# A change to a kernel

A Trainium2 kernel in Tile for eight cores. Each change is traced through the code before it is run; then its result is given, and at the end why.

## The inputs

From the reference program:

~~~python
kernel_name = 'mk_conv_seq_d1_conv_nhwc256_f00ea6'
~~~

The reference program's inputs, by name, type and shape, before any split over the cores:

~~~text
x: bfloat16 [16, 64, 64, 256]
L0_conv_qkv_w: bfloat16 [256, 768]
L0_conv_qkv_b: bfloat16 [768]
L0_conv_proj_w: bfloat16 [256, 256]
L0_conv_proj_b: bfloat16 [256]
L0_conv_n1_w: bfloat16 [256]
L0_conv_n1_b: bfloat16 [256]
L0_conv_n2_w: bfloat16 [256]
L0_conv_n2_b: bfloat16 [256]
L0_conv_mlp_w1: bfloat16 [256, 512]
L0_conv_mlp_b1: bfloat16 [512]
L0_conv_mlp_w2: bfloat16 [512, 256]
L0_conv_mlp_b2: bfloat16 [256]
~~~

## The kernel

This version passes the check below.

~~~python
import numpy as np
import concourse.bass as bass
import concourse.tile as tile
from concourse import mybir
from concourse.libnrt import ArmIdentity
from concourse.kernels.custom_comms.operand import get_peer_info
BF = mybir.dt.bfloat16
F32 = mybir.dt.float32
U16 = mybir.dt.uint16
ACT = mybir.ActivationFunctionType
ALU = mybir.AluOpType
POOL = mybir.EngineType.Pool
SP = mybir.EngineType.SP
NARM = 512
Q0 = [0, 10, 19, 28, 37, 46, 55]
QN = [10, 9, 9, 9, 9, 9, 9]
K0 = [0, 9, 18, 27, 36, 45, 53]
GROUPS = [[0, 1, 2, 3], [4, 5, 6]]
STYPE = [0, 1, 1, 1, 1, 1, 2]
SCALE = 32 ** -0.5
BIG = -30000.0
def input_shard_spec():
    return {"x": (("core_a", "core_b", "hbm"), None, None, None)}
def _rel(s, i):
    return min(max(i - 1, 0), 61) - K0[s]
def _mask_tables():
    left = np.zeros((128, 128), np.float32)
    for r in range(9):
        for a in range(11):
            for b in range(11):
                if not (r <= a <= r + 2):
                    left[r, a * 11 + b] = BIG
                if not (r <= b <= r + 2):
                    left[9 + r, a * 11 + b] = BIG
    offs = {}
    cols = []
    o = 0
    for ty, s in ((0, 0), (1, 1), (2, 6)):
        for gi, g in enumerate(GROUPS):
            offs[(ty, gi)] = o
            for blk in g:
                for i in range(Q0[s], Q0[s] + QN[s]):
                    for j in range(Q0[blk], Q0[blk] + QN[blk]):
                        v = np.zeros(32, np.float32)
                        v[_rel(s, i)] = 1.0
                        v[9 + _rel(blk, j)] = 1.0
                        cols.append(v)
                        o += 1
    right = np.stack(cols, axis=1)
    l4 = np.zeros((128, 128), np.float32)
    r4 = np.zeros((128, o), np.float32)
    for g in range(4):
        l4[32 * g:32 * g + 32] = left[:32]
        r4[32 * g:32 * g + 32] = right
    return l4, r4, offs, o
def kernel(tc, ins, outs):
    nc = tc.nc
    I = {k.replace("L0_conv_", ""): v for k, v in ins.items()}
    x2d = I["x"].rearrange("b h w c -> (b h w) c")
    out2d = outs[0].rearrange("b h w c -> (b h w) c")
    l4, r4, moffs, mtot = _mask_tables()
    l4_d = nc.inline_tensor(l4, name="mask_left")
    r4_d = nc.inline_tensor(r4, name="mask_right")
    eye_d = nc.inline_tensor(np.eye(128, dtype=np.float32), name="eye128")
    log2pa = {}
    for k in range(NARM):
        a = ArmIdentity(k, n=NARM)
        log2pa[(a.node_id_4, a.logical)] = a.pa
    from contextlib import ExitStack
    es = ExitStack()
    with es:
        sb = lambda name, bufs: es.enter_context(tc.sbuf_pool(name=name, bufs=bufs))
        cp = sb("const", 1)
        xp = sb("xp", 2)
        hp = sb("hp", 2)
        ap = sb("ap", 1)
        qkp = sb("qkp", 2)
        vp = sb("vp", 2)
        pp = sb("pp", 2)
        rp = sb("rp", 2)
        tp = sb("tp", 2)
        gp = sb("gp", 2)
        op = sb("op", 2)
        sp = sb("sp", 2)
        psS = es.enter_context(tc.psum_pool(name="psS", bufs=1))
        psO = es.enter_context(tc.psum_pool(name="psO", bufs=1))
        psW = es.enter_context(tc.psum_pool(name="psW", bufs=2))
        xT = [xp.tile([128, 2, 4096], BF, name=f"xT{i}", tag="xT") for i in range(2)]
        def load(img):
            for j in range(4):
                nc.sync.dma_start_transpose(
                    xT[img][:, :, j * 1024:(j + 1) * 1024],
                    x2d[img * 4096 + j * 1024: img * 4096 + (j + 1) * 1024, :],
                )
        def const(shape, dt, name):
            return cp.tile(shape, dt, name=name)
        wqkv_raw = const([128, 2, 768], BF, "wqkv_raw")
        wqkv = const([128, 2, 768], BF, "wqkv")
        wp = const([128, 2, 256], BF, "wp")
        w1_raw = const([128, 2, 512], BF, "w1_raw")
        w1 = const([128, 2, 512], BF, "w1")
        w2 = const([128, 4, 256], BF, "w2")
        vecs = const([128, 18], BF, "vecs")
        vecf = const([128, 18], F32, "vecf")
        b2b = const([128, 2, 256], BF, "b2b")
        ident = const([128, 128], BF, "ident")
        ml = const([128, 128], BF, "ml")
        mr = const([128, mtot], BF, "mr")
        ones = const([128, 32], BF, "ones")
        half = const([128, 1], F32, "half")
        qkb = const([128, 4], F32, "qkb")
        pbe = const([128, 2], F32, "pbe")
        b1e = const([128, 4], F32, "b1e")
        vbb = const([128, 2], BF, "vbb")
        load(0)
        nc.scalar.dma_start(wqkv_raw[:], I["qkv_w"].rearrange("(k p) m -> p k m", p=128))
        nc.scalar.dma_start(wp[:], I["proj_w"].rearrange("(k p) m -> p k m", p=128))
        nc.scalar.dma_start(w1_raw[:], I["mlp_w1"].rearrange("(k p) m -> p k m", p=128))
        nc.scalar.dma_start(w2[:], I["mlp_w2"].rearrange("(k p) m -> p k m", p=128))
        with nc.allow_non_contiguous_dma("small vectors"):
            for nm, c, n in (("n1_w", 0, 2), ("n1_b", 2, 2), ("n2_w", 4, 2), ("n2_b", 6, 2), ("qkv_b", 8, 6), ("proj_b", 14, 2)):
                nc.scalar.dma_start(vecs[:, c:c + n], I[nm].rearrange("(m p) -> p m", p=128))
            b1c = const([128, 4], BF, "b1c")
            nc.scalar.dma_start(b1c[:], I["mlp_b1"].rearrange("(m p) -> p m", p=128))
            for t in range(2):
                nc.scalar.dma_start(b2b[:, t, :], I["mlp_b2"][:].partition_broadcast(128))
        nc.gpsimd.dma_start(ident[:], eye_d[:])
        nc.gpsimd.dma_start(ml[:], l4_d[:])
        nc.gpsimd.dma_start(mr[:], r4_d[:])
        nc.vector.memset(ones[:], 1.0)
        nc.vector.memset(half[:], 0.5)
        nc.vector.tensor_copy(vecf[:, 0:16], vecs[:, 0:16])
        for k in range(2):
            nc.vector.tensor_scalar(wqkv[:, k, :], wqkv_raw[:, k, :], vecf[:, k:k + 1], None, op0=ALU.mult)
            nc.vector.tensor_scalar(w1[:, k, :], w1_raw[:, k, :], vecf[:, 4 + k:5 + k], None, op0=ALU.mult)
        for m in range(6):
            pb = psW.tile([128, 512], F32, name="pw", tag="w")
            for k in range(2):
                nc.tensor.matmul(pb[:, 0:1], wqkv_raw[:, k, m * 128:(m + 1) * 128], vecs[:, 2 + k:3 + k], start=(k == 0), stop=(k == 1))
            if m < 4:
                nc.vector.tensor_tensor(qkb[:, m:m + 1], pb[:, 0:1], vecf[:, 8 + m:9 + m], op=ALU.add)
            else:
                nc.vector.tensor_tensor(vbb[:, m - 4:m - 3], pb[:, 0:1], vecf[:, 8 + m:9 + m], op=ALU.add)
        for m in range(2):
            pb = psW.tile([128, 512], F32, name="pw", tag="w")
            for k in range(2):
                nc.tensor.matmul(pb[:, 0:1], wp[:, k, m * 128:(m + 1) * 128], vbb[:, k:k + 1], start=(k == 0), stop=(k == 1))
            nc.vector.tensor_tensor(pbe[:, m:m + 1], pb[:, 0:1], vecf[:, 14 + m:15 + m], op=ALU.add)
        for m in range(4):
            pb = psW.tile([128, 512], F32, name="pw", tag="w")
            for k in range(2):
                nc.tensor.matmul(pb[:, 0:1], w1_raw[:, k, m * 128:(m + 1) * 128], vecs[:, 6 + k:7 + k], start=(k == 0), stop=(k == 1))
            nc.vector.tensor_tensor(b1e[:, m:m + 1], pb[:, 0:1], b1c[:, m:m + 1], op=ALU.add)
        def asinh(dst, src, t0, n):
            x = src[:, :, t0:t0 + n]
            u = tp.tile([128, 2, 512], F32, name="u", tag="u")
            L = tp.tile([128, 2, 512], BF, name="L", tag="L")
            sg = tp.tile([128, 2, 512], BF, name="sg", tag="sg")
            uu = u[:, :, :n]
            nc.scalar.activation(uu, x, ACT.Square)
            nc.vector.tensor_scalar(uu, uu, 1.0, None, op0=ALU.add)
            nc.gpsimd.tensor_tensor(uu, uu, half[:, 0:1].unsqueeze(2).to_broadcast([128, 2, n]), op=ALU.pow)
            nc.vector.tensor_scalar(sg[:, :, :n].bitcast(U16), x.bitcast(U16), 0x7FFF, None, op0=ALU.bitwise_and)
            nc.vector.tensor_tensor(uu, sg[:, :, :n], uu, op=ALU.add)
            nc.scalar.activation(L[:, :, :n], uu, ACT.Ln)
            sg = tp.tile([128, 2, 512], BF, name="sg2", tag="sg2")
            nc.vector.tensor_scalar(sg[:, :, :n].bitcast(U16), x.bitcast(U16), 0x8000, 0x3F80, op0=ALU.bitwise_and, op1=ALU.bitwise_or)
            nc.gpsimd.tensor_tensor(dst[:, :, t0:t0 + n], L[:, :, :n], sg[:, :, :n], op=ALU.mult)
        def qkv(h1, s):
            Kt = qkp.tile([128, 2, 7, 121], BF, name="Kt", tag="K")
            Qt = qkp.tile([128, 2, 640], BF, name="Qt", tag="Q")
            Vt = vp.tile([128, 7, 256], BF, name="Vt", tag="V")
            Wt = qkp.tile([128, 2, 7, 121], BF, name="Wt", tag="W")
            h1v = h1[:].rearrange("p k (r c) -> p k r c", c=64)
            for k in range(2):
                for b in range(7):
                    nc.gpsimd.tensor_copy(Wt[:, k, b, :].rearrange("p (r c) -> p r c", c=11),
                                          h1v[:, k, K0[s]:K0[s] + 11, K0[b]:K0[b] + 11])
            nq = QN[s] * 64
            hn = nq // 2
            for hh in range(2):
                for b0, nb in ((0, 4), (4, 3)):
                    ps = psW.tile([128, 512], F32, name="pw", tag="w")
                    for k in range(2):
                        nc.tensor.matmul(ps[:, :nb * 121], wqkv[:, k, (2 + hh) * 128:(3 + hh) * 128],
                                         Wt[:, k, b0:b0 + nb, :].rearrange("p b t -> p (b t)"), start=(k == 0), stop=(k == 1))
                    nc.vector.tensor_scalar(Kt[:, hh, b0:b0 + nb, :].rearrange("p b t -> p (b t)"), ps[:, :nb * 121], qkb[:, 2 + hh:3 + hh], None, op0=ALU.add)
                for j in range(2):
                    ps = psW.tile([128, 512], F32, name="pw", tag="w")
                    t0 = Q0[s] * 64 + j * hn
                    for k in range(2):
                        nc.tensor.matmul(ps[:, :hn], wqkv[:, k, hh * 128:(hh + 1) * 128], h1[:, k, t0:t0 + hn], start=(k == 0), stop=(k == 1))
                    nc.vector.tensor_scalar(Qt[:, hh, j * hn:(j + 1) * hn], ps[:, :hn], qkb[:, hh:hh + 1], None, op0=ALU.add)
            for b0 in range(0, 7, 2):
                nb = min(2, 7 - b0)
                ps = psW.tile([128, 512], F32, name="pw", tag="w")
                for b in range(nb):
                    for k in range(2):
                        nc.tensor.matmul(ps[:121, b * 256:(b + 1) * 256], Wt[:, k, b0 + b, :], wqkv[:, k, 512:768], start=(k == 0), stop=(k == 1))
                nc.vector.tensor_copy(Vt[:121, b0:b0 + nb, :], ps[:121, :nb * 256].rearrange("p (b c) -> p b c", b=nb))
            return Qt, Kt, Vt
        def attn(A, s, QKV):
            Qt, Kt, Vt = QKV
            nr = QN[s]
            Qv = Qt[:].rearrange("p h (r c) -> p h r c", c=64)
            Av = A[:].rearrange("p h (r c) -> p h r c", c=64)
            for gi, grp in enumerate(GROUPS):
                offs = {}
                o = 0
                for b in grp:
                    offs[b] = o
                    o += nr * QN[b]
                n = o
                mo = moffs[(STYPE[s], gi)]
                for hh in range(2):
                    S = psS.tile([128, 4, 512], F32, name="S", tag="S")
                    for g in range(4):
                        nc.tensor.matmul(S[:121, g, :n], ml[32 * g:32 * g + 18, :121], mr[32 * g:32 * g + 18, mo:mo + n],
                                         start=True, stop=False, tile_position=(32 * g, 0))
                    for b in grp:
                        w = QN[b]
                        for g in range(4):
                            nc.tensor.matmul(S[:121, g, offs[b]:offs[b] + nr * w],
                                             Kt[32 * g:32 * g + 32, hh, b, :],
                                             Qv[32 * g:32 * g + 32, hh, 0:nr, Q0[b]:Q0[b] + w],
                                             start=False, stop=(b == grp[-1]), tile_position=(32 * g, 0))
                    P = pp.tile([128, 4, 370], BF, name="P", tag="P")
                    nc.scalar.activation(P[:121, :, :n], S[:121, :, :n], ACT.Exp, scale=SCALE)
                    O = psO.tile([128, 512], F32, name="O", tag="O")
                    D = psO.tile([128, 512], F32, name="D", tag="D")
                    for g in range(4):
                        nc.tensor.matmul(D[32 * g:32 * g + 32, :n], ones[:121, :32], P[:121, g, :n],
                                         start=True, stop=True, tile_position=(0, 32 * g))
                    for b in grp:
                        w = QN[b]
                        for g in range(4):
                            nc.tensor.matmul(O[32 * g:32 * g + 32, offs[b]:offs[b] + nr * w],
                                             Vt[:121, b, hh * 128 + 32 * g:hh * 128 + 32 * g + 32],
                                             P[:121, g, offs[b]:offs[b] + nr * w],
                                             start=True, stop=True, tile_position=(0, 32 * g))
                    r = rp.tile([128, 370], F32, name="r", tag="r")
                    nc.scalar.activation(r[:, :n], D[:, :n], ACT.Ln)
                    nc.scalar.activation(r[:, :n], r[:, :n], ACT.Exp, scale=-1.0)
                    lo = 0
                    if gi == 0:
                        lo = nr * 10
                        nc.vector.tensor_tensor(Av[:, hh, Q0[s]:Q0[s] + nr, 0:10],
                                                O[:, :lo].rearrange("p (r c) -> p r c", c=10),
                                                r[:, :lo].rearrange("p (r c) -> p r c", c=10), op=ALU.mult)
                    c0 = 10 if gi == 0 else 37
                    nc.vector.tensor_tensor(
                        Av[:, hh, Q0[s]:Q0[s] + nr, c0:c0 + 27].rearrange("p r (b c) -> p b r c", c=9),
                        O[:, lo:n].rearrange("p (b r c) -> p b r c", b=3, c=9),
                        r[:, lo:n].rearrange("p (b r c) -> p b r c", b=3, c=9), op=ALU.mult)
        def proj(A, xt, t0):
            for m in range(2):
                ps = psW.tile([128, 512], F32, name="pw", tag="w")
                for hh in range(2):
                    nc.tensor.matmul(ps[:], wp[:, hh, m * 128:(m + 1) * 128], A[:, hh, t0:t0 + 512], start=(hh == 0), stop=(hh == 1))
                nc.vector.scalar_tensor_tensor(xt[:, m, t0:t0 + 512], ps[:], pbe[:, m:m + 1], xt[:, m, t0:t0 + 512], op0=ALU.add, op1=ALU.add)
        def mlp(img, h2, xt, t0):
            G = gp.tile([128, 4, 512], BF, name="G", tag="G")
            S = psS.tile([128, 4, 512], F32, name="S", tag="S")
            for m in range(4):
                for k in range(2):
                    nc.tensor.matmul(S[:, m, :], w1[:, k, m * 128:(m + 1) * 128], h2[:, k, t0:t0 + 512], start=(k == 0), stop=(k == 1))
                nc.scalar.activation(G[:, m, :], S[:, m, :], ACT.Gelu, bias=b1e[:, m:m + 1])
            for j in range(2):
                ps = psW.tile([128, 512], F32, name="pw", tag="w")
                for t in range(2):
                    for k in range(4):
                        nc.tensor.matmul(ps[:, t * 256:(t + 1) * 256], G[:, k, j * 256 + t:j * 256 + 256:2], w2[:, k, :], start=(k == 0), stop=False)
                    for c in range(2):
                        nc.tensor.matmul(ps[:, t * 256 + c * 128:t * 256 + (c + 1) * 128],
                                         xt[:, c, t0 + j * 256 + t:t0 + j * 256 + 256:2], ident[:], start=False, stop=(c == 1))
                ot = op.tile([128, 512], BF, name="ot", tag="ot")
                nc.vector.tensor_tensor(ot[:], ps[:], b2b[:].rearrange("p t c -> p (t c)"), op=ALU.add)
                send(img, t0 + j * 256, ot)
        def send(img, tok, ot):
            st = sp.tile([128, 7, 512], BF, name="st", tag="st")
            dst = lambda q: out2d[(q * 2 + img) * 4096 + tok:(q * 2 + img) * 4096 + tok + 256, :].rearrange("(p t) c -> p (t c)", t=2)
            with tc.collective(replica_groups=[list(range(8))], shared_outs=[st[:]], sems=1, alternate_barrier_sems=True) as cc:
                sem = cc.sems[0]
                for arm in tc.SwitchCoreId([POOL, SP], n=NARM):
                    r = arm.logical % 8
                    base = arm.logical - r
                    root = log2pa[(arm.node_id_4, base)]
                    if r != 0:
                        pi = get_peer_info(arm.pa, root)
                        cc.remote_dma(st[:, r - 1, :], ot[:], remote_sem=sem, pid=pi.peer_pid,
                                      routing_id=pi.peer_routing_id, dma_engine_mask=pi.peer_dma_mask)
                    else:
                        tot = sum(bin(get_peer_info(log2pa[(arm.node_id_4, base + q)], arm.pa).peer_dma_mask).count("1") for q in range(1, 8))
                        cc.wait_entry_barrier(synchronizes=[st[:]])
                        cc.wait_inc(sem, tot, acquire=[st[:]])
                        nc.sync.dma_start(dst(0), ot[:])
                        for q in range(1, 8):
                            nc.sync.dma_start(dst(q), st[:, q - 1, :])
        h1 = [None, None]
        def front(img):
            h1[img] = hp.tile([128, 2, 4096], BF, name=f"h1_{img}", tag="h")
            for j in range(8):
                asinh(h1[img], xT[img], j * 512, 512)
        def attention(img):
            A = ap.tile([128, 2, 4096], BF, name=f"A{img}", tag="A")
            for s in range(7):
                attn(A, s, qkv(h1[img], s))
            return A
        def back(img, A):
            h2 = hp.tile([128, 2, 4096], BF, name=f"h2_{img}", tag="h")
            for j in range(8):
                proj(A, xT[img], j * 512)
                asinh(h2, xT[img], j * 512, 512)
            nc.scalar.preload_act_table_set("gelu_and_others")
            for j in range(8):
                mlp(img, h2, xT[img], j * 512)
        SET = "natural_log_exp_and_others"
        nc.scalar.preload_act_table_set(SET)
        front(0)
        load(1)
        A = attention(0)
        front(1)
        back(0, A)
        nc.scalar.preload_act_table_set(SET)
        A = attention(1)
        back(1, A)
~~~

## The check

Each version is built for the chip and then run in the instruction-level simulator with its race detector on. The run must end, and the outputs must be finite and agree with the reference within bounds. A version can fail by a data race, a semaphore race, a deadlock, NaN or inf, wrong values, a read of memory that it has not written, or a refusal by the build. The simulator fills memory that was never written with NaN and refuses most reads of bytes that still belong to an earlier tile. Tile gives a tile its slot at its first write; tiles of one tag take their slots in the order in which the code first writes them, while other ready work may be reordered; a deadlock over slots is found when the kernel is built. The race detector takes semaphore waits and drains, with what follows from them, as order. Queue order serves between TensorE's matmuls and transposes, except in the row-tile case below; on another engine it does not order a compute instruction's write after an earlier compute instruction's read, whatever the distance. It also counts as data races, when nothing orders them, two engines on one PSUM bank and 32-partition quadrant, reads included; two matmuls from different row tiles of one tiling mode into one bank and quadrant; and two Pool instructions in which different Q7 cores both read or both write the same 16 partitions, the cores being counted from each operand's start partition. A wait on an engine's compute instruction covers its earlier compute instructions. Most reads of SBUF or PSUM bytes last written under another tensor's name are refused, padding included.

## Change 1, to the kernel above

~~~diff
--- before.py
+++ after.py
@@ -12,9 +12,9 @@
 POOL = mybir.EngineType.Pool
 SP = mybir.EngineType.SP
 NARM = 512
-Q0 = [0, 10, 19, 28, 37, 46, 55]
-QN = [10, 9, 9, 9, 9, 9, 9]
-K0 = [0, 9, 18, 27, 36, 45, 53]
+Q0 = [0, 9, 18, 27, 36, 45, 54]
+QN = [9, 9, 9, 9, 9, 9, 10]
+K0 = [0, 8, 17, 26, 35, 44, 53]
 GROUPS = [[0, 1, 2, 3], [4, 5, 6]]
 STYPE = [0, 1, 1, 1, 1, 1, 2]
 SCALE = 32 ** -0.5
@@ -70,212 +70,252 @@
     es = ExitStack()
     with es:
         sb = lambda name, bufs: es.enter_context(tc.sbuf_pool(name=name, bufs=bufs))
+        es.enter_context(tc.manual_schedule(engines={mybir.EngineType.Activation}))
         cp = sb("const", 1)
-        xp = sb("xp", 2)
-        hp = sb("hp", 2)
-        ap = sb("ap", 1)
+        xp = sb("xp", 16)
+        hp = sb("hp", 3)
+        h2p = sb("h2p", 4)
         qkp = sb("qkp", 2)
+        wp_ = sb("wp_", 1)
         vp = sb("vp", 2)
         pp = sb("pp", 2)
         rp = sb("rp", 2)
         tp = sb("tp", 2)
-        gp = sb("gp", 2)
+        gp = sb("gp", 4)
         op = sb("op", 2)
         sp = sb("sp", 2)
         psS = es.enter_context(tc.psum_pool(name="psS", bufs=1))
         psO = es.enter_context(tc.psum_pool(name="psO", bufs=1))
         psW = es.enter_context(tc.psum_pool(name="psW", bufs=2))
-        xT = [xp.tile([128, 2, 4096], BF, name=f"xT{i}", tag="xT") for i in range(2)]
+        xT = [[xp.tile([128, 2, 512], BF, name=f"xT{i}_{j}", tag="xT") for j in range(8)] for i in range(2)]
         def load(img):
-            for j in range(4):
-                nc.sync.dma_start_transpose(
-                    xT[img][:, :, j * 1024:(j + 1) * 1024],
-                    x2d[img * 4096 + j * 1024: img * 4096 + (j + 1) * 1024, :],
-                )
+            for j in range(8):
+                nc.sync.dma_start_transpose(xT[img][j][:], x2d[img * 4096 + j * 512: img * 4096 + (j + 1) * 512, :])
         def const(shape, dt, name):
             return cp.tile(shape, dt, name=name)
-        wqkv_raw = const([128, 2, 768], BF, "wqkv_raw")
+        wqkv_raw = gp.tile([128, 2, 768], BF, name="wqkv_raw", tag="G")
+        w1_raw = gp.tile([128, 2, 512], BF, name="w1_raw", tag="G")
         wqkv = const([128, 2, 768], BF, "wqkv")
         wp = const([128, 2, 256], BF, "wp")
-        w1_raw = const([128, 2, 512], BF, "w1_raw")
         w1 = const([128, 2, 512], BF, "w1")
         w2 = const([128, 4, 256], BF, "w2")
         vecs = const([128, 18], BF, "vecs")
         vecf = const([128, 18], F32, "vecf")
+        b1c = const([128, 4], BF, "b1c")
         b2b = const([128, 2, 256], BF, "b2b")
         ident = const([128, 128], BF, "ident")
         ml = const([128, 128], BF, "ml")
         mr = const([128, mtot], BF, "mr")
         ones = const([128, 32], BF, "ones")
-        half = const([128, 1], F32, "half")
-        qkb = const([128, 4], F32, "qkb")
+        qkb = const([128, 2], F32, "qkb")
         pbe = const([128, 2], F32, "pbe")
         b1e = const([128, 4], F32, "b1e")
         vbb = const([128, 2], BF, "vbb")
+        SET = "natural_log_exp_and_others"
         load(0)
-        nc.scalar.dma_start(wqkv_raw[:], I["qkv_w"].rearrange("(k p) m -> p k m", p=128))
-        nc.scalar.dma_start(wp[:], I["proj_w"].rearrange("(k p) m -> p k m", p=128))
-        nc.scalar.dma_start(w1_raw[:], I["mlp_w1"].rearrange("(k p) m -> p k m", p=128))
-        nc.scalar.dma_start(w2[:], I["mlp_w2"].rearrange("(k p) m -> p k m", p=128))
+        nc.scalar.preload_act_table_set(SET)
         with nc.allow_non_contiguous_dma("small vectors"):
+            nc.scalar.dma_start(wqkv_raw[:], I["qkv_w"].rearrange("(k p) m -> p k m", p=128))
             for nm, c, n in (("n1_w", 0, 2), ("n1_b", 2, 2), ("n2_w", 4, 2), ("n2_b", 6, 2), ("qkv_b", 8, 6), ("proj_b", 14, 2)):
                 nc.scalar.dma_start(vecs[:, c:c + n], I[nm].rearrange("(m p) -> p m", p=128))
-            b1c = const([128, 4], BF, "b1c")
-            nc.scalar.dma_start(b1c[:], I["mlp_b1"].rearrange("(m p) -> p m", p=128))
+            nc.gpsimd.dma_start(ml[:], l4_d[:])
+            nc.gpsimd.dma_start(mr[:], r4_d[:])
+            nc.gpsimd.dma_start(ident[:], eye_d[:])
+            nc.sync.dma_start(wp[:], I["proj_w"].rearrange("(k p) m -> p k m", p=128))
+            nc.sync.dma_start(w1_raw[:], I["mlp_w1"].rearrange("(k p) m -> p k m", p=128))
+            nc.sync.dma_start(w2[:], I["mlp_w2"].rearrange("(k p) m -> p k m", p=128))
+            nc.sync.dma_start(b1c[:], I["mlp_b1"].rearrange("(m p) -> p m", p=128))
             for t in range(2):
-                nc.scalar.dma_start(b2b[:, t, :], I["mlp_b2"][:].partition_broadcast(128))
-        nc.gpsimd.dma_start(ident[:], eye_d[:])
-        nc.gpsimd.dma_start(ml[:], l4_d[:])
-        nc.gpsimd.dma_start(mr[:], r4_d[:])
+                nc.sync.dma_start(b2b[:, t, :], I["mlp_b2"][:].partition_broadcast(128))
+        load(1)
         nc.vector.memset(ones[:], 1.0)
-        nc.vector.memset(half[:], 0.5)
         nc.vector.tensor_copy(vecf[:, 0:16], vecs[:, 0:16])
         for k in range(2):
             nc.vector.tensor_scalar(wqkv[:, k, :], wqkv_raw[:, k, :], vecf[:, k:k + 1], None, op0=ALU.mult)
-            nc.vector.tensor_scalar(w1[:, k, :], w1_raw[:, k, :], vecf[:, 4 + k:5 + k], None, op0=ALU.mult)
-        for m in range(6):
+        def fold_bias(dst, w, m, src, add):
             pb = psW.tile([128, 512], F32, name="pw", tag="w")
             for k in range(2):
-                nc.tensor.matmul(pb[:, 0:1], wqkv_raw[:, k, m * 128:(m + 1) * 128], vecs[:, 2 + k:3 + k], start=(k == 0), stop=(k == 1))
-            if m < 4:
-                nc.vector.tensor_tensor(qkb[:, m:m + 1], pb[:, 0:1], vecf[:, 8 + m:9 + m], op=ALU.add)
-            else:
-                nc.vector.tensor_tensor(vbb[:, m - 4:m - 3], pb[:, 0:1], vecf[:, 8 + m:9 + m], op=ALU.add)
-        for m in range(2):
-            pb = psW.tile([128, 512], F32, name="pw", tag="w")
+                nc.tensor.matmul(pb[:, 0:1], w[:, k, m * 128:(m + 1) * 128], src[k], start=(k == 0), stop=(k == 1))
+            nc.vector.tensor_tensor(dst, pb[:, 0:1], add, op=ALU.add)
+        def fold1():
+            n1b = [vecs[:, 2 + k:3 + k] for k in range(2)]
+            for m in range(2):
+                fold_bias(qkb[:, m:m + 1], wqkv_raw, m, n1b, vecf[:, 8 + m:9 + m])
+            for m in range(2):
+                fold_bias(vbb[:, m:m + 1], wqkv_raw, 4 + m, n1b, vecf[:, 12 + m:13 + m])
+        def fold2():
             for k in range(2):
-                nc.tensor.matmul(pb[:, 0:1], wp[:, k, m * 128:(m + 1) * 128], vbb[:, k:k + 1], start=(k == 0), stop=(k == 1))
-            nc.vector.tensor_tensor(pbe[:, m:m + 1], pb[:, 0:1], vecf[:, 14 + m:15 + m], op=ALU.add)
-        for m in range(4):
-            pb = psW.tile([128, 512], F32, name="pw", tag="w")
-            for k in range(2):
-                nc.tensor.matmul(pb[:, 0:1], w1_raw[:, k, m * 128:(m + 1) * 128], vecs[:, 6 + k:7 + k], start=(k == 0), stop=(k == 1))
-            nc.vector.tensor_tensor(b1e[:, m:m + 1], pb[:, 0:1], b1c[:, m:m + 1], op=ALU.add)
-        def asinh(dst, src, t0, n):
-            x = src[:, :, t0:t0 + n]
-            u = tp.tile([128, 2, 512], F32, name="u", tag="u")
-            L = tp.tile([128, 2, 512], BF, name="L", tag="L")
-            sg = tp.tile([128, 2, 512], BF, name="sg", tag="sg")
-            uu = u[:, :, :n]
-            nc.scalar.activation(uu, x, ACT.Square)
-            nc.vector.tensor_scalar(uu, uu, 1.0, None, op0=ALU.add)
-            nc.gpsimd.tensor_tensor(uu, uu, half[:, 0:1].unsqueeze(2).to_broadcast([128, 2, n]), op=ALU.pow)
-            nc.vector.tensor_scalar(sg[:, :, :n].bitcast(U16), x.bitcast(U16), 0x7FFF, None, op0=ALU.bitwise_and)
-            nc.vector.tensor_tensor(uu, sg[:, :, :n], uu, op=ALU.add)
-            nc.scalar.activation(L[:, :, :n], uu, ACT.Ln)
-            sg = tp.tile([128, 2, 512], BF, name="sg2", tag="sg2")
-            nc.vector.tensor_scalar(sg[:, :, :n].bitcast(U16), x.bitcast(U16), 0x8000, 0x3F80, op0=ALU.bitwise_and, op1=ALU.bitwise_or)
-            nc.gpsimd.tensor_tensor(dst[:, :, t0:t0 + n], L[:, :, :n], sg[:, :, :n], op=ALU.mult)
-        def qkv(h1, s):
+                nc.vector.tensor_scalar(w1[:, k, :], w1_raw[:, k, :], vecf[:, 4 + k:5 + k], None, op0=ALU.mult)
+            for m in range(2):
+                fold_bias(pbe[:, m:m + 1], wp, m, [vbb[:, k:k + 1] for k in range(2)], vecf[:, 14 + m:15 + m])
+            for m in range(4):
+                fold_bias(b1e[:, m:m + 1], w1_raw, m, [vecs[:, 6 + k:7 + k] for k in range(2)], b1c[:, m:m + 1])
+        class Asinh:
+            def __init__(self, dst, src, before=None):
+                self.dst, self.src, self.before = dst, src, before
+            def prep(self):
+                if self.before:
+                    self.before()
+                self.u = tp.tile([128, 2, 512], F32, name="u", tag="u")
+                nc.gpsimd.tensor_tensor(self.u[:], self.src[:], self.src[:], op=ALU.mult)
+            def p1(self):
+                u, x = self.u, self.src
+                nc.scalar.activation(u[:], u[:], ACT.Ln, bias=1.0)
+                nc.scalar.activation(u[:], u[:], ACT.Exp, scale=0.5)
+                sg = tp.tile([128, 2, 512], BF, name="sg", tag="sg")
+                nc.vector.tensor_scalar(sg[:].bitcast(U16), x[:].bitcast(U16), 0x7FFF, None, op0=ALU.bitwise_and)
+                nc.vector.tensor_tensor(u[:], sg[:], u[:], op=ALU.add)
+            def p2(self):
+                u, x = self.u, self.src
+                sg = tp.tile([128, 2, 512], BF, name="sg", tag="sg")
+                d = self.dst
+                L = tp.tile([128, 2, 512], BF, name="L", tag="L")
+                nc.scalar.activation(L[:], u[:], ACT.Ln)
+                nc.vector.tensor_scalar(sg[:].bitcast(U16), x[:].bitcast(U16), 0x8000, 0x3F80, op0=ALU.bitwise_and, op1=ALU.bitwise_or)
+                v = lambda t: t[:].rearrange("p k (r c) -> p k r c", c=64)
+                nc.gpsimd.tensor_tensor(d, v(L), v(sg), op=ALU.mult)
+        big = lambda nm: hp.tile([128, 64, 2, 64], BF, name=nm, tag="h")
+        h1 = [None, None]
+        A = [None, None]
+        H2 = {}
+        G = {}
+        def a1(img, j):
+            return Asinh(h1[img][:, 8 * j:8 * j + 8].rearrange("p r k c -> p k r c"), xT[img][j])
+        def proj(img, j):
+            for m in range(2):
+                ps = psW.tile([128, 512], F32, name="pw", tag="w")
+                for hh in range(2):
+                    nc.tensor.matmul(ps[:].rearrange("p (r c) -> p r c", c=64), wp[:, hh, m * 128:(m + 1) * 128],
+                                     A[img][:, 8 * j:8 * j + 8, hh, :], start=(hh == 0), stop=(hh == 1))
+                xt = xT[img][j]
+                nc.vector.scalar_tensor_tensor(xt[:, m, :], ps[:], pbe[:, m:m + 1], xt[:, m, :], op0=ALU.add, op1=ALU.add)
+        def a2(img, j):
+            H2[img, j] = h = h2p.tile([128, 2, 512], BF, name=f"h2_{img}_{j}", tag="h2")
+            return Asinh(h[:].rearrange("p k (r c) -> p k r c", c=64), xT[img][j], before=lambda: proj(img, j))
+        def qkv(img, s):
+            hv = h1[img]
             Kt = qkp.tile([128, 2, 7, 121], BF, name="Kt", tag="K")
             Qt = qkp.tile([128, 2, 640], BF, name="Qt", tag="Q")
             Vt = vp.tile([128, 7, 256], BF, name="Vt", tag="V")
-            Wt = qkp.tile([128, 2, 7, 121], BF, name="Wt", tag="W")
-            h1v = h1[:].rearrange("p k (r c) -> p k r c", c=64)
-            for k in range(2):
-                for b in range(7):
-                    nc.gpsimd.tensor_copy(Wt[:, k, b, :].rearrange("p (r c) -> p r c", c=11),
-                                          h1v[:, k, K0[s]:K0[s] + 11, K0[b]:K0[b] + 11])
-            nq = QN[s] * 64
-            hn = nq // 2
-            for hh in range(2):
-                for b0, nb in ((0, 4), (4, 3)):
-                    ps = psW.tile([128, 512], F32, name="pw", tag="w")
-                    for k in range(2):
-                        nc.tensor.matmul(ps[:, :nb * 121], wqkv[:, k, (2 + hh) * 128:(3 + hh) * 128],
-                                         Wt[:, k, b0:b0 + nb, :].rearrange("p b t -> p (b t)"), start=(k == 0), stop=(k == 1))
-                    nc.vector.tensor_scalar(Kt[:, hh, b0:b0 + nb, :].rearrange("p b t -> p (b t)"), ps[:, :nb * 121], qkb[:, 2 + hh:3 + hh], None, op0=ALU.add)
-                for j in range(2):
-                    ps = psW.tile([128, 512], F32, name="pw", tag="w")
-                    t0 = Q0[s] * 64 + j * hn
-                    for k in range(2):
-                        nc.tensor.matmul(ps[:, :hn], wqkv[:, k, hh * 128:(hh + 1) * 128], h1[:, k, t0:t0 + hn], start=(k == 0), stop=(k == 1))
-                    nc.vector.tensor_scalar(Qt[:, hh, j * hn:(j + 1) * hn], ps[:, :hn], qkb[:, hh:hh + 1], None, op0=ALU.add)
-            for b0 in range(0, 7, 2):
-                nb = min(2, 7 - b0)
+            Wt = wp_.tile([128, 2, 7, 121], BF, name="Wt", tag="W")
+            work = []
+            def window(b):
+                nc.gpsimd.tensor_copy(Wt[:, :, b, :].rearrange("p k (r c) -> p k r c", c=11),
+                                      hv[:, K0[s]:K0[s] + 11, :, K0[b]:K0[b] + 11].rearrange("p r k c -> p k r c"))
+            def kproj(hh, b0, nb):
+                ps = psW.tile([128, 512], F32, name="pw", tag="w")
+                for k in range(2):
+                    nc.tensor.matmul(ps[:, :nb * 121], wqkv[:, k, (2 + hh) * 128:(3 + hh) * 128],
+                                     Wt[:, k, b0:b0 + nb, :].rearrange("p b t -> p (b t)"), start=(k == 0), stop=(k == 1))
+                nc.vector.tensor_copy(Kt[:, hh, b0:b0 + nb, :].rearrange("p b t -> p (b t)"), ps[:, :nb * 121])
+            def qproj(hh, r0, nr):
+                ps = psW.tile([128, 512], F32, name="pw", tag="w")
+                for k in range(2):
+                    nc.tensor.matmul(ps[:, :nr * 64].rearrange("p (r c) -> p r c", c=64), wqkv[:, k, hh * 128:(hh + 1) * 128],
+                                     hv[:, Q0[s] + r0:Q0[s] + r0 + nr, k, :], start=(k == 0), stop=(k == 1))
+                nc.vector.tensor_scalar(Qt[:, hh, r0 * 64:(r0 + nr) * 64], ps[:, :nr * 64], qkb[:, hh:hh + 1], None, op0=ALU.add)
+            def vproj(b0, nb):
                 ps = psW.tile([128, 512], F32, name="pw", tag="w")
                 for b in range(nb):
                     for k in range(2):
                         nc.tensor.matmul(ps[:121, b * 256:(b + 1) * 256], Wt[:, k, b0 + b, :], wqkv[:, k, 512:768], start=(k == 0), stop=(k == 1))
                 nc.vector.tensor_copy(Vt[:121, b0:b0 + nb, :], ps[:121, :nb * 256].rearrange("p (b c) -> p b c", b=nb))
-            return Qt, Kt, Vt
-        def attn(A, s, QKV):
-            Qt, Kt, Vt = QKV
-            nr = QN[s]
-            Qv = Qt[:].rearrange("p h (r c) -> p h r c", c=64)
-            Av = A[:].rearrange("p h (r c) -> p h r c", c=64)
-            for gi, grp in enumerate(GROUPS):
-                offs = {}
+            def w4():
+                for b in range(7):
+                    window(b)
+            n2 = QN[s] - 5
+            work = [w4,
+                    lambda: (qproj(0, 0, 5), qproj(0, 5, n2)),
+                    lambda: (kproj(0, 0, 4), kproj(0, 4, 3)),
+                    lambda: (vproj(0, 2), vproj(2, 2)),
+                    lambda: (vproj(4, 2), vproj(6, 1)),
+                    lambda: (qproj(1, 0, 5), qproj(1, 5, n2)),
+                    lambda: (kproj(1, 0, 4), kproj(1, 4, 3))]
+            return (Qt, Kt, Vt), work
+        class HG:
+            def __init__(self, img, s, gi, hh, QKV):
+                self.img, self.s, self.gi, self.hh = img, s, gi, hh
+                self.Qt, self.Kt, self.Vt = QKV
+                self.grp = GROUPS[gi]
+                self.nr = QN[s]
+                self.offs = {}
                 o = 0
-                for b in grp:
-                    offs[b] = o
-                    o += nr * QN[b]
-                n = o
-                mo = moffs[(STYPE[s], gi)]
-                for hh in range(2):
-                    S = psS.tile([128, 4, 512], F32, name="S", tag="S")
+                for b in self.grp:
+                    self.offs[b] = o
+                    o += self.nr * QN[b]
+                self.n = o
+            def scores(self):
+                n, nr, hh, offs = self.n, self.nr, self.hh, self.offs
+                mo = moffs[(STYPE[self.s], self.gi)]
+                Qv = self.Qt[:].rearrange("p h (r c) -> p h r c", c=64)
+                self.S = S = psS.tile([128, 4, 512], F32, name="S", tag="S")
+                for g in range(4):
+                    nc.tensor.matmul(S[:121, g, :n], ml[32 * g:32 * g + 18, :121], mr[32 * g:32 * g + 18, mo:mo + n],
+                                     start=True, stop=False, tile_position=(32 * g, 0))
+                for b in self.grp:
+                    w = QN[b]
                     for g in range(4):
-                        nc.tensor.matmul(S[:121, g, :n], ml[32 * g:32 * g + 18, :121], mr[32 * g:32 * g + 18, mo:mo + n],
-                                         start=True, stop=False, tile_position=(32 * g, 0))
-                    for b in grp:
-                        w = QN[b]
-                        for g in range(4):
-                            nc.tensor.matmul(S[:121, g, offs[b]:offs[b] + nr * w],
-                                             Kt[32 * g:32 * g + 32, hh, b, :],
-                                             Qv[32 * g:32 * g + 32, hh, 0:nr, Q0[b]:Q0[b] + w],
-                                             start=False, stop=(b == grp[-1]), tile_position=(32 * g, 0))
-                    P = pp.tile([128, 4, 370], BF, name="P", tag="P")
-                    nc.scalar.activation(P[:121, :, :n], S[:121, :, :n], ACT.Exp, scale=SCALE)
-                    O = psO.tile([128, 512], F32, name="O", tag="O")
-                    D = psO.tile([128, 512], F32, name="D", tag="D")
+                        nc.tensor.matmul(S[:121, g, offs[b]:offs[b] + nr * w],
+                                         self.Kt[32 * g:32 * g + 32, hh, b, :],
+                                         Qv[32 * g:32 * g + 32, hh, 0:nr, Q0[b]:Q0[b] + w],
+                                         start=False, stop=(b == self.grp[-1]), tile_position=(32 * g, 0))
+            def exp(self):
+                n = self.n
+                self.P = P = pp.tile([128, 4, 360], BF, name="P", tag="P")
+                nc.scalar.activation(P[:121, :, :n], self.S[:121, :, :n], ACT.Exp, scale=SCALE)
+            def pv(self):
+                n, nr, hh, offs, P = self.n, self.nr, self.hh, self.offs, self.P
+                self.O = O = psO.tile([128, 512], F32, name="O", tag="O")
+                self.D = D = psO.tile([128, 512], F32, name="D", tag="D")
+                for g in range(4):
+                    nc.tensor.matmul(D[32 * g:32 * g + 32, :n], ones[:121, :32], P[:121, g, :n],
+                                     start=True, stop=True, tile_position=(0, 32 * g))
+                for b in self.grp:
+                    w = QN[b]
                     for g in range(4):
-                        nc.tensor.matmul(D[32 * g:32 * g + 32, :n], ones[:121, :32], P[:121, g, :n],
+                        nc.tensor.matmul(O[32 * g:32 * g + 32, offs[b]:offs[b] + nr * w],
+                                         self.Vt[:121, b, hh * 128 + 32 * g:hh * 128 + 32 * g + 32],
+                                         P[:121, g, offs[b]:offs[b] + nr * w],
                                          start=True, stop=True, tile_position=(0, 32 * g))
-                    for b in grp:
-                        w = QN[b]
-                        for g in range(4):
-                            nc.tensor.matmul(O[32 * g:32 * g + 32, offs[b]:offs[b] + nr * w],
-                                             Vt[:121, b, hh * 128 + 32 * g:hh * 128 + 32 * g + 32],
-                                             P[:121, g, offs[b]:offs[b] + nr * w],
-                                             start=True, stop=True, tile_position=(0, 32 * g))
-                    r = rp.tile([128, 370], F32, name="r", tag="r")
-                    nc.scalar.activation(r[:, :n], D[:, :n], ACT.Ln)
-                    nc.scalar.activation(r[:, :n], r[:, :n], ACT.Exp, scale=-1.0)
-                    lo = 0
-                    if gi == 0:
-                        lo = nr * 10
-                        nc.vector.tensor_tensor(Av[:, hh, Q0[s]:Q0[s] + nr, 0:10],
-                                                O[:, :lo].rearrange("p (r c) -> p r c", c=10),
-                                                r[:, :lo].rearrange("p (r c) -> p r c", c=10), op=ALU.mult)
-                    c0 = 10 if gi == 0 else 37
-                    nc.vector.tensor_tensor(
-                        Av[:, hh, Q0[s]:Q0[s] + nr, c0:c0 + 27].rearrange("p r (b c) -> p b r c", c=9),
-                        O[:, lo:n].rearrange("p (b r c) -> p b r c", b=3, c=9),
-                        r[:, lo:n].rearrange("p (b r c) -> p b r c", b=3, c=9), op=ALU.mult)
-        def proj(A, xt, t0):
-            for m in range(2):
-                ps = psW.tile([128, 512], F32, name="pw", tag="w")
-                for hh in range(2):
-                    nc.tensor.matmul(ps[:], wp[:, hh, m * 128:(m + 1) * 128], A[:, hh, t0:t0 + 512], start=(hh == 0), stop=(hh == 1))
-                nc.vector.scalar_tensor_tensor(xt[:, m, t0:t0 + 512], ps[:], pbe[:, m:m + 1], xt[:, m, t0:t0 + 512], op0=ALU.add, op1=ALU.add)
-        def mlp(img, h2, xt, t0):
-            G = gp.tile([128, 4, 512], BF, name="G", tag="G")
+            def norm(self):
+                n, nr, hh, s, O = self.n, self.nr, self.hh, self.s, self.O
+                r = rp.tile([128, 360], F32, name="r", tag="r")
+                nc.scalar.activation(r[:, :n], self.D[:, :n], ACT.Ln)
+                nc.scalar.activation(r[:, :n], r[:, :n], ACT.Exp, scale=-1.0)
+                rows = A[self.img][:, Q0[s]:Q0[s] + nr, hh]
+                runs = [(0, 4)] if self.gi == 0 else [(4, 2), (6, 1)]
+                for b0, nb in runs:
+                    w, lo = QN[b0], self.offs[b0]
+                    hi = lo + nb * nr * w
+                    src = lambda t: t[:, lo:hi].rearrange("p (b r c) -> p b r c", b=nb, c=w)
+                    nc.vector.tensor_tensor(rows[:, :, Q0[b0]:Q0[b0] + nb * w].rearrange("p r (b c) -> p b r c", c=w),
+                                            src(O), src(r), op=ALU.mult)
+        def mlp1(img, j):
+            g = gp.tile([128, 4, 512], BF, name="G", tag="G")
             S = psS.tile([128, 4, 512], F32, name="S", tag="S")
+            h2 = H2[img, j]
             for m in range(4):
                 for k in range(2):
-                    nc.tensor.matmul(S[:, m, :], w1[:, k, m * 128:(m + 1) * 128], h2[:, k, t0:t0 + 512], start=(k == 0), stop=(k == 1))
-                nc.scalar.activation(G[:, m, :], S[:, m, :], ACT.Gelu, bias=b1e[:, m:m + 1])
-            for j in range(2):
-                ps = psW.tile([128, 512], F32, name="pw", tag="w")
-                for t in range(2):
-                    for k in range(4):
-                        nc.tensor.matmul(ps[:, t * 256:(t + 1) * 256], G[:, k, j * 256 + t:j * 256 + 256:2], w2[:, k, :], start=(k == 0), stop=False)
-                    for c in range(2):
-                        nc.tensor.matmul(ps[:, t * 256 + c * 128:t * 256 + (c + 1) * 128],
-                                         xt[:, c, t0 + j * 256 + t:t0 + j * 256 + 256:2], ident[:], start=False, stop=(c == 1))
-                ot = op.tile([128, 512], BF, name="ot", tag="ot")
-                nc.vector.tensor_tensor(ot[:], ps[:], b2b[:].rearrange("p t c -> p (t c)"), op=ALU.add)
-                send(img, t0 + j * 256, ot)
+                    nc.tensor.matmul(S[:, m, :], w1[:, k, m * 128:(m + 1) * 128], h2[:, k, :], start=(k == 0), stop=(k == 1))
+                nc.scalar.activation(g[:, m, :], S[:, m, :], ACT.Gelu, bias=b1e[:, m:m + 1])
+            G[img, j] = g
+        def gelu_batch(img, js):
+            nc.scalar.preload_act_table_set("gelu_and_others")
+            for j in js:
+                mlp1(img, j)
+            nc.scalar.preload_act_table_set(SET)
+        def mlp2(img, j, i):
+            g, xt = G[img, j], xT[img][j]
+            ps = psW.tile([128, 512], F32, name="pw", tag="w")
+            for t in range(2):
+                for k in range(4):
+                    nc.tensor.matmul(ps[:, t * 256:(t + 1) * 256], g[:, k, i * 256 + t:i * 256 + 256:2], w2[:, k, :], start=(k == 0), stop=False)
+                for c in range(2):
+                    nc.tensor.matmul(ps[:, t * 256 + c * 128:t * 256 + (c + 1) * 128],
+                                     xt[:, c, i * 256 + t:i * 256 + 256:2], ident[:], start=False, stop=(c == 1))
+            ot = op.tile([128, 512], BF, name="ot", tag="ot")
+            nc.vector.tensor_tensor(ot[:], ps[:], b2b[:].rearrange("p t c -> p (t c)"), op=ALU.add)
+            send(img, j * 512 + i * 256, ot)
         def send(img, tok, ot):
             st = sp.tile([128, 7, 512], BF, name="st", tag="st")
             dst = lambda q: out2d[(q * 2 + img) * 4096 + tok:(q * 2 + img) * 4096 + tok + 256, :].rearrange("(p t) c -> p (t c)", t=2)
@@ -296,31 +336,121 @@
                         nc.sync.dma_start(dst(0), ot[:])
                         for q in range(1, 8):
                             nc.sync.dma_start(dst(q), st[:, q - 1, :])
-        h1 = [None, None]
-        def front(img):
-            h1[img] = hp.tile([128, 2, 4096], BF, name=f"h1_{img}", tag="h")
-            for j in range(8):
-                asinh(h1[img], xT[img], j * 512, 512)
-        def attention(img):
-            A = ap.tile([128, 2, 4096], BF, name=f"A{img}", tag="A")
-            for s in range(7):
-                attn(A, s, qkv(h1[img], s))
-            return A
-        def back(img, A):
-            h2 = hp.tile([128, 2, 4096], BF, name=f"h2_{img}", tag="h")
-            for j in range(8):
-                proj(A, xT[img], j * 512)
-                asinh(h2, xT[img], j * 512, 512)
-            nc.scalar.preload_act_table_set("gelu_and_others")
-            for j in range(8):
-                mlp(img, h2, xT[img], j * 512)
-        SET = "natural_log_exp_and_others"
-        nc.scalar.preload_act_table_set(SET)
-        front(0)
-        load(1)
-        A = attention(0)
-        front(1)
-        back(0, A)
-        nc.scalar.preload_act_table_set(SET)
-        A = attention(1)
-        back(1, A)
+        class Fill:
+            def __init__(self, units):
+                self.todo = [*units]
+                self.half = False
+                self.ready = False
+            def step(self):
+                if not self.todo:
+                    return
+                unit = self.todo[0]
+                if not self.half:
+                    if not self.ready:
+                        unit.prep()
+                    unit.p1()
+                    self.half = True
+                    self.ready = False
+                    if len(self.todo) > 1:
+                        self.todo[1].prep()
+                        self.ready = True
+                else:
+                    unit.p2()
+                    self.half = False
+                    self.todo.pop(0)
+            def add(self, units):
+                first = not self.todo
+                self.todo += units
+                if self.todo and not self.ready and not (self.half and len(self.todo) < 2):
+                    self.todo[1 if self.half else 0].prep()
+                    self.ready = True
+            def drain(self, n=99):
+                while self.todo and n:
+                    self.step()
+                    n -= 1
+        fill = Fill([])
+        h1[0] = big("h1_0")
+        fill.add([a1(0, 0), a1(0, 1), a1(0, 2)])
+        fill.drain(1)
+        fold1()
+        fill.drain()
+        A[0] = big("A0")
+        h1[1] = big("h1_1")
+        units = {}
+        for s in range(5):
+            units[s] = [(a1, 0, s + 3)]
+            units[7 + s] = [(a1, 1, s + 3)]
+        units[5] = [(a1, 1, 0)]
+        units[6] = [(a1, 1, 1), (a1, 1, 2)]
+        units[7] += [(a2, 0, 0)]
+        units[8] += [(a2, 0, 1), (a2, 0, 2)]
+        units[9] += [(a2, 0, 3)]
+        units[10] += [(a2, 0, 4)]
+        units[11] += [(a2, 0, 5), (a2, 0, 6)]
+        units[12] = [(a2, 0, 7)]
+        units[13] = []
+        gelu_after = {9: (0, range(0, 4)), 12: (0, range(4, 8))}
+        pieces = {10: [(0, 0, 0), (0, 0, 1), (0, 1, 0)], 11: [(0, 1, 1), (0, 2, 0), (0, 2, 1)],
+                  12: [(0, 3, 0), (0, 3, 1)], 13: [(0, 4, 0), (0, 4, 1), (0, 5, 0), (0, 5, 1)]}
+        nxt, work = qkv(0, 0)
+        for w in work:
+            w()
+        hgs = []
+        prev = None
+        cur = [HG(0, 0, gi, hh, nxt) for hh in range(2) for gi in range(2)]
+        cur[0].scores()
+        for g in range(14):
+            img, s = divmod(g, 7)
+            if g == 7:
+                A[1] = big("A1")
+                fold2()
+            if g + 1 < 14:
+                nxt, work = qkv(*divmod(g + 1, 7))
+                work[0]()
+                work = work[1:]
+                after = [HG(*divmod(g + 1, 7), gi, hh, nxt) for hh in range(2) for gi in range(2)]
+            else:
+                work, after = [], []
+            fill.add([f(a, b) for f, a, b in units[g]])
+            steps = 2 * len(units[g])
+            pcs = [*pieces.get(g, [])]
+            wq = [*work]
+            for i in range(4):
+                hg = cur[i]
+                hg.exp()
+                if i < 3:
+                    cur[i + 1].scores()
+                elif after:
+                    while wq:
+                        wq.pop(0)()
+                    if g not in gelu_after:
+                        after[0].scores()
+                if prev:
+                    prev.norm()
+                hg.pv()
+                prev = hg
+                for _ in range(2):
+                    if wq and i < 3:
+                        wq.pop(0)()
+                if pcs:
+                    mlp2(*pcs.pop(0))
+                k = (steps * (i + 1)) // 4 - (steps * i) // 4
+                fill.drain(k)
+            cur = after
+            if g in gelu_after:
+                im, js = gelu_after[g]
+                gelu_batch(im, js)
+                after[0].scores()
+        prev.norm()
+        mlp2(0, 6, 0)
+        mlp2(0, 6, 1)
+        mlp2(0, 7, 0)
+        mlp2(0, 7, 1)
+        last = None
+        for js in (range(0, 2), range(2, 5), range(5, 8)):
+            fill.add([a2(1, j) for j in js])
+            fill.drain()
+            gelu_batch(1, js)
+            for j in js:
+                mlp2(1, j, 0)
+                mlp2(1, j, 1)
~~~

### Trace

1. Hunks in order.
   - `Q0/QN/K0`: the 10-wide stripe moves from first to last.
   - Pools: ACT gets a manual schedule; `xp` 16 slots of 2 KiB, `hp` 3, `h2p` 4, `wp_` 1, `gp` 4.
   - Weights: `wqkv_raw` and `w1_raw` move to tag `G`. `half` and the K bias go, and `qkb` has 2 columns.
   - `Asinh` splits into `prep/p1/p2`, with the square on Pool and the root by Ln and Exp on ACT.
   - `h1` and `A` become `[128, 64, 2, 64]`.
   - `qkv` returns a work list. `HG` splits attention into `scores/exp/pv/norm`. `mlp` splits into `mlp1` and `mlp2`.
   - `send` is unchanged. `Fill`, `units`, `pieces` and a 14-trip loop replace `front/attention/back`.

2. Stripe tables. For s=1, queries 9..17 have starts 8..16 and `K0`=8, so rel is 0..8. For s=6, queries 54..63 have starts 53..61 and `K0`=53, so rel is 0..8. For s=0 the starts are 0..7. All are below 9, and the last window covers rows 53..63. Group sizes: 36*10=360 and 28*10=280, which fit `P` and `r` at 360. `mtot` is 28*64=1792, as before. The runs `[(4, 2), (6, 1)]` cover widths 9, 9 and 10. These shapes agree.

3. Does dropping the K bias change values? It adds q·b, which is the same for every key of one query, so the softmax cancels it. V bias columns are 12 and 13 with weight blocks 4 and 5, matching the old m=4, 5. Root: `Ln` with `bias=1.0`, then `Exp` with `scale=0.5`, gives sqrt(1+x²). The algebra is kept.

4. Space. PSUM holds S 4 banks, O 1, D 1 and w 2: eight. SBUF in KiB is roughly xp 32, hp 48, h2p 8, qkp 12, Wt 3.3, V 7, P 5.6, r 2.8, tp 16, G 16, ot 2, st 14, const about 14: near 181, well below the 208 the Trainium skill's SBUF page gives as usable.

5. Tag `G`. `wqkv_raw` and `w1_raw` hold two slots. Their last readers are in `fold1` and in `fold2` at g=7. The first four `G` tiles come at the end of g=9, when those readers are already in the code. The second batch, at the end of g=12, needs `mlp2` of j=0..3. `pieces` 10, 11 and 12 emit all eight halves by then. The slots release in time.

6. Tags S, O, D under ACT's fixed order. At i: `exp(i)`, `scores(i+1)`, `prev.norm()`, `pv(i)`. S is rewritten after exp(i) has read it; O and D are rewritten after the previous norm. At g=9 and g=12, `after[0].scores()` is held until after `gelu_batch`, so the Gelu tiles take S between the two. No wait points backwards in ACT order.

7. `Fill` bookkeeping. With one unit, steps=2 and the drains are 0, 1, 0, 1: p1 at i=1, p2 at i=3. With two units, one step per i. So `todo` is empty at the end of each trip, and nothing is carried into the next. `u` has two live tiles at most, matching two slots.

8. `proj` reads through `prep`. `a2(0,0)` is queued at g=7 behind `a1(1,3)`, and its prep reads `A[0]` rows 0..7, which stripe 0 wrote. The norm left over from g=6 is emitted at i=0 of g=7, before the later rows are read. Image 1's `a2` follows the final `prev.norm()`. Closed by that line.

9. Are `h1` rows written before `window` reads them? In each trip `work[0]()` runs `w4` before `fill.add([f(a, b) for f, a, b in units[g]])`. Only units of earlier trips count.
   - Image 0: units j=0..2 are drained first, giving rows 0..23. `qkv(0, 0)` reads rows 0..10.
   - g=0 builds s=1, rows 8..18: written. g=1 builds s=2, rows 17..27: j=3 came in g=0, rows to 31.
   - g=3 builds s=4, rows 35..45: j=5 was done in g=2. g=4 reads 44..54: j=6 in g=3. g=5 reads 53..63: j=7 in g=4.
   
   All of image 0 is covered.

10. The crossing to image 1, g=6. `divmod(7, 7)` is (1, 0), so `work[0]()` reads `hv[:, K0[s]:K0[s] + 11, ...]`, that is `h1[1]` rows 0..10. Writers so far: `units[5] = [(a1, 1, 0)]`, rows 0..7 only. Rows 8..15 come from `a1(1, 1)`, in `units[6] = [(a1, 1, 1), (a1, 1, 2)]`, added after `work[0]()`. Could `Fill` have run it earlier? Step 7 shows that `todo` was empty and the unit object did not exist. So rows 8, 9 and 10, in both k halves, are read by the seven Pool copies ahead of their write in program order.

11. Can the scheduler mend this? Tile takes dependences from code order, so the later `p2` write of rows 8..15 becomes a write after this read and is held behind it. The read stays first on every schedule.

12. What do the bytes hold? `hp` has three slots: `h1_0`, `A0` and `h1_1` are first written in that order, so `h1_1` takes a slot no tile used before. Rows 8..10 were never written and hold NaN fill. The copy carries them into `Wt`, then into K and V of stripe 0. The mask adds a finite -30000 and cannot remove NaN.

13. Later trips: g=7 reads rows 8..18, with j=1, 2 done in g=6; g=8 reads 17..27, with j=3 done in g=7. `A1` takes the `h1_0` slot after that tile's last reads in g=5. `h2p` holds four at most before each Gelu batch. Nothing else fails here.

14. Forecast: one fault is certain on every schedule, the window copy for image 1, stripe 0, at g=6, reading three rows of `h1_1` before any write. It is met as a read of never-written memory; the NaN it carries into K and V is the consequence, and the nearest alternative form of the failure.

Verdict before the run: it reads memory that it has not written, or goes out of bounds (chance of passing: 4 in 100).

### Result

The version read memory that it had not written, or went out of bounds.

~~~text
concourse.bass_interp.WorkerFailure: Worker process crashed during simulation: 1 (exit code 1), 2 (exit code 1), 3 (exit code 1), 4 (exit code 1), 5 (exit code 1), 6 (exit code 1), 7 (exit code 1), 8 (exit code 1)
Worker 1 raised RuntimeError: Attempt to read data for sbuf tensor h1_1_269 (id: 54) accessed memory that's partially uninitialized
(The other workers' errors are in this exception's `raised`, and on stderr.)
~~~

## Trying a fix

Steps 9 and 10 found this: `h1_1_269` in the message is `h1[1]`, whose rows 8 to 10 the window copies for image 1, stripe 0 read at g=6, before `a1(1, 1)` writes rows 8 to 15. That unit has to be finished in trip 5; `units[5]` and `units[6]` decide it.

~~~diff
--- before.py
+++ after.py
@@ -381,6 +381,6 @@
             units[s] = [(a1, 0, s + 3)]
             units[7 + s] = [(a1, 1, s + 3)]
-        units[5] = [(a1, 1, 0)]
-        units[6] = [(a1, 1, 1), (a1, 1, 2)]
+        units[5] = [(a1, 1, 0), (a1, 1, 1)]
+        units[6] = [(a1, 1, 2)]
         units[7] += [(a2, 0, 0)]
         units[8] += [(a2, 0, 1), (a2, 0, 2)]
~~~

Trip 5 now has two units and four steps, so rows 0 to 15 are written before g=6 reads rows 0 to 10. Trip 6 adds rows 16 to 23 before g=7 reads 8 to 18; later trips stay ahead by one unit. The unit order, both `u` slots and the three `hp` slots are unchanged, and `fill` still empties each trip. What remains is a fault later than g=6 that the stopped run never reached. Chance of passing: 87 in 100.

The patched version passed the check.

The run confirms that draining `a1(1, 1)` in trip 5 removes the early read; the patched version was not run on a chip. It cures the fault: one unit moves a trip earlier, and no part of the change is lost. "later trips stay ahead by one unit" is too generous: g=7 needs row 18, and the unit that writes it, `a1(1, 2)`, is the last one finished in trip 6.

## Why change 1 failed

Tile's rule decides the case: a reader emitted before its writer cannot depend on it, and the write is ordered after the read. Before the change `front(1)` filled all of `h1` ahead of `attention(1)`. The same rule catches a Q projection in that trip (see below).

A chip would be harmed too: the code puts the read before the write, so K and V of that stripe would be built in part, for rows 8 to 10, from whatever the slot held (not run).

The trace in hindsight. The forecast was right. Step 10 decided it, with steps 7 and 9 holding. The result confirms the tensor and that the read is refused outright, so the NaN of step 12 is not what stops the run. The patched version keeps the same slots, tags and K-bias removal, which supports steps 3 to 6. Steps 13 ("Nothing else fails here") and 14 ("one fault") miss a second early read with the same cause: at i=0 of g=6 `qproj(0, 5, n2)` for image 1, stripe 0 reads rows 5..8 of `h1[1]`, while `p2` of `a1(1, 1)`, which writes row 8, comes only at i=1. The same patch cures it.

To carry over. When a change interleaves producers with consumers through hand-written per-trip lists, compare the rows of each read with the rows whose writes the code emits before it, in earlier trips or earlier in the same one, above all at the crossing to the next image, where the initial run-ahead that covered the first image may not be repeated.
